# A change to a kernel

A Trainium2 kernel in raw Bass. Each change is traced through the code before it is run; then its result is given, and at the end why.

## The inputs

From the reference program:

~~~python
kernel_name = 'mk_gnn_resnorm_d4_gnn_r8_0a070f'
~~~

The reference program's inputs, by name, type and shape:

~~~text
x: float32 [1024, 512]
src: int32 [16384]
dst: int32 [16384]
L0_gnn_W: float32 [512, 512]
L0_gnn_b: float32 [512]
L0_gnn_diffusion_weights: float32 [4]
L1_gnn_W: float32 [512, 512]
L1_gnn_b: float32 [512]
L2_gnn_wc: float32 [512, 512]
L2_gnn_wn: float32 [512, 512]
L2_gnn_bias: float32 [512]
L3_gnn_Ws: float32 [8, 512, 64]
L3_gnn_Wb: float32 [8, 64]
L3_gnn_a_w: float32 [8, 128]
L3_gnn_a_b: float32 [8]
~~~

## The kernel

This version passes the check below. Parts that the changes do not touch are left out, as marked.

~~~python
from contextlib import ExitStack
import concourse.bass as bass
from concourse import mybir
# ... lines 4 to 9 stand in the diff
P = 128
N = 1024
D = 512
E = 16384
NT = N // P
KT = D // P
HALF = 512
H = 8
DH = D // H
STEPS = 3
EPS = 1e-5
SLOPE = 0.2
GROUP = 256
NG = E // GROUP
NC = GROUP // P
# ... lines 25 to 30 left out
WSCALE = 64.0
ASCALE = 1.0 / 32
EXACT = 2048.0
YW = 2 * (DH + 1)
OS = 9
VMAX, WXMAX = 3.5, 120.0
QMAX, QMIN = 8e6, 1e-30
LN16 = 2.772588722239781
CA = 2
HT = NT // 2 - 1
# ... lines 41 to 46 stand in the diff
    with ExitStack() as ctx:
        def sb(name, shape, dt):
            return ctx.enter_context(nc.sbuf_tensor(name, shape, dt))
        def sem(name):
            return ctx.enter_context(nc.semaphore(name))
        ps = ctx.enter_context(nc.psum_tensor("ps", [P, NT, HALF], F32))
        c32 = sb("c32", [P, NT, N], F32)
        cst = sb("cst", [P, NT, N], F16)
        cts = sb("cts", [P, NT, N], F16)
        adj = sb("adj", [P, NT, N], F16)
        xcur = sb("xcur", [P, NT, D], F32)
        acc = sb("acc", [P, NT, D], F32)
        ub = acc[:].rearrange("p a b -> p (a b)").rearrange("p (q v n) -> p q v n", q=2, v=2)
        xTs = sb("xTs", [P, 2, KT, N], F16)
        xT32 = xTs[:].rearrange("p v k n -> p (v k n)").bitcast(F32).rearrange("p (k n) -> p k n", k=KT)
        big = sb("big", [P, 4 * 2 * KT * D + 4 * NT * D], F16)
# ... lines 63 to 71 left out
        wx = cts[:].rearrange("p a b -> p (a b)").bitcast(F32).rearrange("p (a b) -> p a b", a=NT)
        SLOT = {"W0": 0, "W1": 1, "wc": 2, "wn": 3, "W3": 0}
        c_left = adj
# ... lines 75 to 91 stand in the diff
        ones16 = sb("ones16", [P, P], F16)
        ones_b = sb("ones_b", [1, P], F16)
        sel = sb("sel", [H, H + 1, P], F16)
        epsc = sb("epsc", [P, 1], F32)
# ... lines 96 to 108 left out
        row_i = sb("row_i", [NG, 2], I32)
        width = sb("width", [NG, 1], F32)
        top = sb("top", [NG, 1], F32)
# ... lines 112 to 120 stand in the diff
        f_flag = sb("f_flag", [1, 2], F32)
        iota_n = cflat[:, 0:N]
        oh_far = cflat[:, N:2 * N]
# ... lines 124 to 134 left out
        nan = sb("nan", [P, NT], F32)
        st = sb("st", [P, 2, 6], F32)
        mv = sb("mv", [P, 2, 2], F32)
        std = sb("std", [P, NT], F32)
        rstd = sb("rstd", [P, NT], F32)
        nmr = sb("nmr", [P, NT], F32)
        abT = sb("abT", [P, KT, VCOL + H], F32)
        wa = sb("wa", [P, 2, KT, VCOL + H], F16)
        wbc = sb("wbc", [P, KT], F32)
# ... lines 144 to 166 stand in the diff
        T, EX, PR = (tep[:, 2 * i:2 * i + 2, :] for i in range(3))
        oT = tep[0:DH + 1, 6, :]
        att = tep[:, 7, 0:HALF].rearrange("p (t d) -> p t d", d=DH)
# ... lines 170 to 173 left out
        S = Semaphores()
        def settle(pool):
            pool.wait_ge(S["const_ready"], 13)
# ... lines 177 to 192 left out
        def _(sp):
# ... lines 194 to 197 left out
            sp.dma_start(xT32, xT.rearrange("(k p) n -> p k n", p=P)).then_inc(S["xT_in"], 16)
            sp.dma_start(w0raw, W0.rearrange("(k p) n -> p k n", p=P)).then_inc(S["w_in0"], 16)
            sp.dma_start(b0f, b0.rearrange("(a d) -> a d", a=1)).then_inc(S["early_in"], 16)
            sp.dma_start(dwb[:], dw.rearrange("(a d) -> a d", a=1).broadcast_to([P, STEPS + 1])).then_inc(S["early_in"], 16)
            sp.dma_start(xcur[:], x.rearrange("(t p) d -> p t d", p=P)).then_inc(S["x_in"], 16)
# ... lines 203 to 208 stand in the diff
            flat = abT[:].rearrange("p k c -> p (k c)")
            for q in range(2):
                for u in range(2):
                    c0 = VCOL * u + q
                    sp.dma_start(flat[q * DH:(q + 1) * DH, c0:c0 + 3 * step + 1:step],
                                 aw.rearrange("(j q) (u p) -> q u p j", q=2, p=DH)[q, u],
                                 allow_slow_non_contiguous=True).then_inc(S["small_in"], 16)
            sp.wait_ge(S["h_done"], NT)
            for n, w in enumerate((W1T, wc, wn, W3, W3T)):
# ... lines 218 to 228 stand in the diff
            pool.iota(first_i[:, 1, :].rearrange("p (q two) -> p q two", two=2), [[-1, NQ], [0, 2]],
                      base=N - WIN0, channel_multiplier=0).then_inc(S["cols"], 1)
            pool.memset(zero[:], 0.0).then_inc(S["cols"], 1)
            pool.memset(id32[:], 0.0).then_inc(S["const_ready"], 1)
# ... lines 233 to 267 left out
            for layer in range(3):
                with pool.Fori(0, NT) as t:
                    pool.wait_ge(S["x_ready"], t + (layer * NT + 1))
                    settle(pool)
                    pool.tensor_tensor(cur[:, 1, 1, t, :], xcur[:, t, :], cur[:, 1, 0, t, :],
                                       ALU.subtract).then_inc(S["x_lo"], 1)
# ... lines 274 to 283 stand in the diff
                    pool.wait_ge(S["y_hi"], t + 1)
                    settle(pool)
                    pool.tensor_tensor(yh[:, t, 1], yf[:, i].rearrange("p h e d -> p h (e d)"), yh[:, t, 0],
                                       ALU.subtract).then_inc(S["y_lo"], 1)
# ... lines 288 to 294 stand in the diff
                    for q in range(2):
# ... lines 296 to 317 stand in the diff
                return act.activation(o, i, ACT.Copy, scale=scale, **kw)
            act.wait_ge(S["cols"], 3)
            for half in range(2):
                part = c32[:, half * (NT // 2):(half + 1) * (NT // 2), :].rearrange("p a n -> p (a n)")
                copy(part, zero[:].broadcast_to([P, NT // 2 * N])).then_inc(S["c32z"], 1)
# ... lines 323 to 337 left out
            def distances(i):
                if i >= 2:
                    act.wait_ge(S["lo_act"], i - 1)
                for c in range(QC):
                    act.activation(square[:, i % 2, c, :], iota_lo[:], ACT.Square,
                                   bias=chunks(nslo[:], mine[i])[:, c:c + 1]).then_inc(S["lo_square"], 1)
            def lo_hots(i):
# ... lines 345 to 348 left out
                act.activation(hot_lo[:, q % RING, :], square[:, i % 2].rearrange("p c n -> p (c n)"), ACT.Relu,
                               scale=-1.0, bias=1.0).then_inc(S["lo_act"], 1)
# ... lines 351 to 391 left out
            def z_hi(layer, t, i):
                if layer == 2:
                    act.wait_ge(S["uvc_done"], t + 1)
                    act.wait_ge(S["y_lo"], t + 1)
# ... lines 396 to 401 stand in the diff
                    act.wait_ge(S["z_done"], t + (layer * NT + 1))
                    copy(cur[:, 0, 0, t, :], ps[:, 4 + i, :], 1 / WSCALE).then_inc(S["z_hi"], 1)
            act.activation(std[:, 0:1], epsc[:], ACT.Sqrt).then_inc(S["warm"], 1)
            act.wait_ge(S["warm"], 1)
            for layer in range(3):
# ... lines 407 to 431 left out
                z_hi(layer, NT - 2, 0)
# ... lines 433 to 455 stand in the diff
                    act.wait_ge(S["u_done"], h + 1)
                    copy(ub[:, q], ps[:, 0:4, :].rearrange("p (v a) n -> p v (a n)", v=2)).then_inc(S["ub_ready"], 1)
                def exps(h, q, j):
# ... lines 459 to 461 left out
                    act.activation(EX[:, j % 2, :], T[:, j % 2, :], ACT.Exp,
                                   bias=vc[:, 1, bass.ds(j * H + h, 1)]).then_inc(S["e_ready"], 1)
# ... lines 464 to 468 left out
                with act.Fori(0, H // 2) as hp:
                    for q in range(2):
                        h = hp * 2 + q
                        for j in range(NT):
                            exps(h, q, j)
# ... lines 474 to 492 stand in the diff
            def three(bank, lhs, rhs, start=True, stop=True):
                for k in range(KT):
# ... lines 495 to 497 left out
            def part(bank, lhs, rhs, k, n, start=True, stop=True):
# ... lines 499 to 517 left out
            def h_part(t, k):
# ... lines 519 to 521 left out
                bank = ps[:, h_bank(t), :]
# ... lines 523 to 601 left out
            def attention_vectors():
                pe.wait_ge(S["w_in5"], 16)
                pe.wait_ge(S["small_in"], SMALL)
                for k in range(KT):
                    for j in range(KT):
                        mm(ps[:, 7, k * 64:k * 64 + VCOL + H], stage[:, 0, j, k * P:(k + 1) * P], abT[:, j, :],
                           start=j == 0, stop=j == KT - 1)
                for v in range(2):
# ... lines 610 to 615 stand in the diff
            for k in range(1, STEPS + 1):
# ... lines 617 to 635 left out
                if k == 1:
# ... lines 637 to 643 stand in the diff
                free(NT - 1)
                step(NT - 1, False)
            def per_tile(layer, products, before_last=None):
                pe.wait_ge(S["y_ready"], layer * NT + 6)
                products(0, 0)
                with pe.Fori(0, NT // 2 - 2) as r:
                    for i in (1, 0):
                        t = r * 2 + (2 - i)
                        transposes(layer, t + 1, 1 - i)
                        products(t, i)
                transposes(layer, NT - 2, 0)
                pe.wait_ge(S["xT_in2"], layer * NT + NT - 2)
                transposes(layer, NT - 1, 1)
                products(NT - 3, 1)
                if before_last is not None:
                    before_last()
                products(NT - 2, 0)
# ... lines 661 to 709 left out
            def products3(t, i):
                product(2, "W3", 4 + i, "wx_done", "wx_in", t + 1, t)
# ... lines 712 to 722 stand in the diff
                for half in range(2):
                    ins = three(ps[0:VCOL + H, 6 + half, :], lambda k: [wa[:, v, k, :] for v in range(2)],
# ... lines 725 to 748 stand in the diff
                ins.then_inc(S["w_done"], 1)
                with pe.Fori(0, H) as h:
# ... lines 751 to 779 left out
                with pe.Fori(0, H // 2) as hp:
                    for q in range(2):
# ... lines 782 to 791 left out
                                u_spread(h + 1)
# ... lines 793 to 827 stand in the diff
            dve.sem_inc(S["p_ready"], 2)
            dve.sem_inc(S["back_free"], 1)
            dve.sem_inc(S["z_lo"], 2)
            dve.sem_inc(S["alpha_in"], 2)
            dve.sem_inc(S["wx_in"], 2)
            dve.sem_inc(S["left_t"], 1)
# ... lines 834 to 843 stand in the diff
                links[0] += 1
                ins.then_inc(S["link"], 1)
                dve.wait_ge(S["link"], links[0])
# ... lines 847 to 1024 left out
            ts(flags[:, 1:2], f_flag[:, 1:2], EXACT, None, ALU.is_gt).then_inc(S["big_in"], 1)
            link(ts(abT[:], ps[:, 7, 0:256].rearrange("p (k c) -> p k c", c=64)[:, :, 0:VCOL + H], WSCALE, None, ALU.mult))
# ... lines 1027 to 1032 stand in the diff
                for i in range(2):
                    products_in1(r * 2 + i, i)
# ... lines 1035 to 1052 left out
            def total2(t):
                dve.wait_ge(S["gather2_done"], t + 1)
                stt(xcur[:, t, :], ps[:, t, :], gsc[:, bass.ds(t, 1)], xcur[:, t, :],
                    ALU.mult, ALU.add).then_inc(S["y_ready"], 1)
            norm_loop(2, total2)
            def wx_evict(t, i):
# ... lines 1059 to 1125 stand in the diff
                    ins.then_inc(S["glink"], 1)
                    dve.wait_ge(S["glink"], glinks[0])
# ... lines 1128 to 1174 left out
                def head_out(h):
# ... lines 1176 to 1184 left out
                    xs = xcur[:, :, bass.ds(h * DH, DH)]
# ... lines 1186 to 1195 left out
                            weights(h, j)
                        head_out(h)
# ... lines 1198 to 1259 stand in the diff
    from concourse.bass_utils import run_bass_kernel_spmd
# ... lines 1261 to 1278 left out
~~~

## The check

Each version is built for the chip and then run in the instruction-level simulator with its race detector on. The run must end, and the outputs must be finite and agree with the reference within bounds. A version can fail by a data race, a semaphore race, a deadlock, NaN or inf, wrong values, a read of memory that it has not written, or a refusal by the build. The simulator fills memory that was never written with NaN and refuses most reads of bytes that still belong to an earlier tile.

## Change 1, to the kernel above

~~~diff
--- before.py
+++ after.py
@@ -4,6 +4,7 @@
 from concourse.alu_op_type import AluOpType as ALU
 F32 = mybir.dt.float32
 F16 = mybir.dt.float16
+BF16 = mybir.dt.bfloat16
 I32 = mybir.dt.int32
 ACT = mybir.ActivationFunctionType
 AX = mybir.AxisListType.X
@@ -41,6 +42,13 @@
 VCOL = 32
 BSCALE = 64.0
 BASE_IN, LO_IN, HI_IN, REL_IN, F_LO_IN, NEG_IN, PLACE_IN, BAD_IN, F_KEY_IN = range(3, 12)
+BIG = 2.0 ** 40
+HALVES = H // 4
+CZ, AHEAD = 4, 4
+DENSE_BANK = (6, 7, 0, 1, 2, 3, 4, 5, 6, 7, 0, 1, 6, 7, 0, 1)
+DENSE_BEFORE = {8: 0, 9: 1, 10: 2, 11: 3, 12: 8, 13: 9, 14: 10, 15: 11}
+EARLY = 4
+LAST_BANKS = ((0, 3), (3, 6), (6, NT))
 def window(q):
     return q + WIN0
 def build(nc, x, xT, src, dst, W0, b0, dw, W1T, b1, wc, wn, b2, W3, W3T, b3, b3T, aw, ab, out):
@@ -75,17 +83,18 @@
         ct_left = acc[:].rearrange("p a b -> p (a b)").bitcast(F16).rearrange("p (a n) -> p a n", a=NT)
         y0 = 2 * KT * D
         yh = big[:, y0:y0 + NT * 2 * H * YW].rearrange("p (t v h n) -> p t v h n", t=NT, v=2, h=H)
-        yq = [b.rearrange("p (t v n) -> p t v n", t=NT, v=2) for b in
-              (big[:, 0:NT * 2 * YW], big[:, y0 + NT * 2 * H * YW:y0 + NT * 2 * (H + 1) * YW])]
         yf = acc[:].rearrange("p a b -> p (a b)")[:, 0:2 * H * YW].rearrange(
             "p (q h e d) -> p q h e d", q=2, h=H, e=2)
-        cz = (adj, ct_left)
-        xflat = xTs[:].rearrange("p v k n -> p (v k n)").bitcast(F32)
-        uf = xflat[:, 0:2 * N].rearrange("p (q n) -> p q n", q=2)
-        uf0 = acc[:].rearrange("p a b -> p (a b)")[:, 2 * H * YW:2 * H * YW + N]
+        xT16 = xTs[:].rearrange("p v k n -> p (v k n)").rearrange("p (a n) -> p a n", a=NT)
+        cz = (adj, ct_left, xT16, cts)
+        uf = big[:, 0:2 * KT * D].bitcast(F32).rearrange("p (q n) -> p q n", q=2)
         OW = OS * (DH + 1)
-        comb = xflat[:, 2 * N:2 * N + 2 * OW].rearrange("p (q t d) -> p q t d", q=2, t=OS)
-        attf = xflat[:, 2 * N + 2 * OW:2 * N + 2 * OW + D].rearrange("p (t d) -> p t d", d=DH)
+        cfree = c32[:].rearrange("p a n -> p (a n)")
+        dense_end = NT * H * (DH + 1)
+        dense = cfree[:, 0:dense_end].rearrange("p (t h d) -> p t h d", t=NT, h=H)
+        above = cfree[:, dense_end:dense_end + AHEAD * N // 2].bitcast(BF16).rearrange("p (b n) -> p b n", b=AHEAD)
+        comb = cfree[:, dense_end + AHEAD * N // 2:dense_end + AHEAD * N // 2 + 2 * OW].rearrange(
+            "p (q t d) -> p q t d", q=2, t=OS)
         iota_lo = sb("iota_lo", [P, P], F16)
         id32 = sb("id32", [P, P], F32)
         id16 = sb("id16", [P, P], F16)
@@ -112,9 +121,10 @@
         base = sb("base", [NG, 1], F32)
         first_i = sb("first_i", [1, 3, NG], I32)
         zero = sb("zero", [P, 1], F32)
-        nslo = sb("nslo", [P, NG, NC], F32)
-        key16 = sb("key16", [P, NG, NC], F16)
-        lo16 = sb("lo16", [P, NG, NC], F16)
+        early = sb("early", [P, 2 * NG * NC], F32)
+        nslo = early[:, 0:NG * NC].rearrange("p (g c) -> p g c", c=NC)
+        key16 = early[:, NG * NC:3 * NG * NC // 2].bitcast(F16).rearrange("p (g c) -> p g c", c=NC)
+        lo16 = early[:, 3 * NG * NC // 2:2 * NG * NC].bitcast(F16).rearrange("p (g c) -> p g c", c=NC)
         far = spare[:, 3 * D:3 * D + NC * NG].rearrange("p (g c) -> p g c", c=NC)
         far_at = sb("far_at", [P, 2], F32)
         flags = sb("flags", [1, 4], I32)
@@ -144,23 +154,27 @@
         abc = sb("abc", [H, 1], F32)
         crow = sb("crow", [H, 3], F32)
         vc = sb("vc", [P, 2, NT * H], F32)
+        uT = vc[0:H * NT].rearrange("p a n -> p (a n)")
         wxh = xTs[:].rearrange("p v k n -> p (v k n)").bitcast(F32)[:, 0:2 * NT * (DH + 1)].rearrange(
             "p (q t d) -> p q t d", q=2, t=NT)
         rden = sb("rden", [P, 2, 4], F32)
-        nv = sb("nv", [P, NT, H], F32)
+        vb = sb("vb", [P, NT, H], F32)
+        uc = sb("uc", [P, H, NT], F32)
+        abb = sb("abb", [P, H], F32)
+        crowb = sb("crowb", [P, H], F32)
+        u_rows = nc.dram_tensor("u_rows", (H, N), F32).ap()
         qc = sb("qc", [P, H, OS], F32)
         rdf = sb("rdf", [P, 2, OS], F32)
         ln16 = sb("ln16", [P, 1], F32)
-        st8 = sb("st8", [P, NT, 12], F32)
+        st8 = early[:, 0:18 * NT].rearrange("p (t s) -> p t s", t=NT)
         mv8 = sb("mv8", [P, NT, 2], F32)
-        mcol = sb("mcol", [P, NT, H], F32)
+        mcol = uc[:].rearrange("p h t -> p (h t)").rearrange("p (t h) -> p t h", t=NT)
         wm = sb("wm", [P, NT], F32)
         lim = sb("lim", [P, 4], F32)
         rows = tep[0:H]
         zrow, mrow, _, _, z0, vrow, qrow = (rows[:, i, :] for i in range(7))
         urow = rows[:, 2:4, :]
         wrow = qrow
-        usf = rows[:, 7, :].bitcast(F16).rearrange("p (v n) -> p v n", v=2)
         seen, most = tep[:, 2, :], tep[:, 3, :]
         us = adj[0:H].rearrange("p a b -> p (a b)")[:, 0:4 * N].rearrange(
             "p (v a n) -> p v a n", v=2, a=2)
@@ -203,6 +217,7 @@
             for i, b in enumerate((b1, b2, b3)):
                 sp.dma_start(bb[:, i, :], b.rearrange("(a d) -> a d", a=1).broadcast_to([P, D])).then_inc(S["small_in"], 16)
             sp.dma_start(wbc[:], b3T).then_inc(S["small_in"], 16)
+            sp.dma_start(abb[:], ab.rearrange("(a h) -> a h", a=1).broadcast_to([P, H])).then_inc(S["small_in"], 16)
             sp.dma_start(abc[:], ab.rearrange("(h a) -> h a", a=1)).then_inc(S["small_in"], 16)
             sp.wait_ge(S["const_ready"], 10)
             step = VCOL + H + 2
@@ -218,11 +233,17 @@
                 if n >= 2:
                     sp.wait_ge(S["w_lo"], n - 1)
                 sp.dma_start(stage[:, n % 2], w.rearrange("(k p) n -> p k n", p=P)).then_inc(S[f"w_in{n + 1}"], 16)
+            sp.wait_ge(S["uT_in"], 1)
+            sp.dma_start(u_rows.rearrange("h (t p) -> (h t) p", p=P), uT).then_inc(S["u_kept"], 16)
+            sp.wait_ge(S["u_kept"], 16)
+            sp.wait_ge(S["wx_done"], NT)
+            for h in range(2):
+                sp.dma_start(uf[:, h], u_rows[h:h + 1].broadcast_to([P, N])).then_inc(S[f"uf_in{h}"], 16)
             for t in range(NT):
                 sp.wait_ge(S["out_odd" if t % 2 else "out_even"], t // 2 + 1)
                 sp.dma_start(out.rearrange("(t p) d -> t p d", p=P)[t], xcur[:, t, :]).then_inc(S["out_done"], 16)
             sp.wait_ge(S["out_done"], 16 * NT)
-        SMALL = 16 * 9
+        SMALL = 16 * 10
         @block.gpsimd
         def _(pool):
             pool.iota(row_i[:, 0:1], [[0, 1]], base=0, channel_multiplier=1).then_inc(S["cols"], 1)
@@ -274,10 +295,6 @@
                     if layer < 2:
                         pool.tensor_tensor(xcur[:, t, :], xcur[:, t, :], bb[:, layer, :],
                                            ALU.add).then_inc(S["xb_ready"], 1)
-                if layer == 1:
-                    pool.wait_ge(S["gather1_done"], NT)
-                    for t in range(NT):
-                        pool.tensor_scalar(cst[:, t, :], cst[:, t, :], -1.0, None, ALU.mult).then_inc(S["neg_ready"], 1)
             with pool.Fori(0, NT // 2) as r:
                 for i in range(2):
                     t = r * 2 + i
@@ -288,7 +305,7 @@
             pool.wait_ge(S["mode"], 1)
             with pool.If(flag(pool, 2)):
                 pool.wait_ge(S["wx_in"], NT + 2)
-                pool.wait_ge(S["uf_ready"], 2)
+                pool.wait_ge(S["uv_done"], 1)
                 pool.memset(wxh[:, :, :, DH:DH + 1], 1.0).then_inc(S["ones_wxh"], 1)
                 pool.wait_ge(S["ones_wxh"], 1)
                 with pool.Fori(0, H // 2) as hp:
@@ -296,22 +313,6 @@
                         h = hp * 2 + q
                         pool.wait_ge(S["back_done"], h + 1)
                         pool.tensor_copy(wxh[:, q, :, 0:DH], wx[:, :, bass.ds(h * DH, DH)]).then_inc(S["wxh_ready"], 1)
-            with pool.Else():
-                def attend(h, q):
-                    pool.wait_ge(S["att_in"], h + 2)
-                    pool.wait_ge(S["den_ready"], h * 2 + 2)
-                    settle(pool)
-                    pool.tensor_tensor(attf, comb[:, q, 0:NT, 0:DH],
-                                       rdf[:, q, 0:NT].unsqueeze(2).broadcast_to([P, NT, DH]),
-                                       ALU.mult).then_inc(S["att_ready"], 1)
-                    pool.wait_ge(S["att_ready"], h + 1)
-                    settle(pool)
-                    xs = xcur[:, :, bass.ds(h * DH, DH)]
-                    pool.tensor_tensor(xs, xs, attf, ALU.add).then_inc(S["att_in"], 1)
-                with pool.Fori(0, H // 2 - 1) as hp:
-                    for q in range(2):
-                        attend(hp * 2 + q, q)
-                attend(H - 2, 0)
         @block.scalar
         def _(act):
             def copy(o, i, scale=1.0, **kw):
@@ -396,6 +397,9 @@
                     for e, f in enumerate((1.0, SLOPE)):
                         act.activation(yf[:, i, :, e, DH], ps[:, 2 + i, VCOL:VCOL + H], ACT.Exp, scale=f / WSCALE,
                                        bias=ln16[:]).then_inc(S["exp_in"], 1)
+                    if isinstance(t, int) and t == NT - 1:
+                        act.wait_ge(S["uc_in"], NT)
+                        act.activation(qc[:, :, 0:NT], uc[:], ACT.Exp, scale=1 - SLOPE).then_inc(S["q_in"], 1)
                     act.wait_ge(S["y_ready3"], t + 1)
                     copy(yh[:, t, 0], yf[:, i].rearrange("p h e d -> p h (e d)")).then_inc(S["y_hi"], 1)
                 else:
@@ -433,23 +437,10 @@
                 if layer < 2:
                     z_hi(layer, NT - 1, 1)
             act.sem_inc(S["e_ready"], 2)
-            act.wait_ge(S["uv_in"], 1)
-            act.activation(qrow, z0, ACT.Exp, scale=1 - SLOPE).then_inc(S["q_row"], 1)
-            def uf_evict(h, q):
-                act.wait_ge(S["uf_done"], h + 1)
-                act.wait_ge(S["cz_ready"], h * NT + NT)
-                copy(uf[:, q], ps[:, 0:2, :].rearrange("p a n -> p (a n)")).then_inc(S["uf_ready"], 1)
-            def y_head(h, q):
-                act.wait_ge(S["head_done"], h + 1)
-                copy(yq[q], yh[:, :, :, bass.ds(h, 1), :].rearrange("p t v h n -> p t v (h n)")).then_inc(S["yq_ready"], 1)
-            act.wait_ge(S["uf_done"], 1)
-            copy(uf0, ps[:, 0:2, :].rearrange("p a n -> p (a n)")).then_inc(S["uf_ready"], 1)
             z_hi(2, NT - 1, 1)
-            act.wait_ge(S["wx_done"], NT)
-            uf_evict(1, 1)
+            act.wait_ge(S["uT_done"], 1)
+            copy(uT, ps[0:H * NT, 2, 0:P]).then_inc(S["uT_in"], 1)
             act.wait_ge(S["y_lo"], NT + 2)
-            y_head(0, 0)
-            y_head(1, 1)
             act.wait_ge(S["mode"], 1)
             with act.If(flag(act, 2)):
                 def u_copy(h, q):
@@ -474,19 +465,42 @@
                             if j == 3:
                                 u_copy(h + 1, 1 - q)
                         o_evict(h)
+                act.activation(std[:, 0:1], epsc[:], ACT.Sqrt).then_inc(S["warm"], 1)
+                act.wait_ge(S["warm"], 3)
+                act.wait_ge(S["mv8_in"], NT)
+                act.activation(std[:], mv8[:, :, 1], ACT.Sqrt, bias=epsc[:]).then_inc(S["std8"], 1)
+                act.wait_ge(S["scale8"], 1)
+                for t in range(0, NT, 2):
+                    act.activation(xcur[:, t, :], xcur[:, t, :], ACT.Identity, bias=nmr[:, t:t + 1], scale=rstd[:, t:t + 1]).then_inc(S["out_even"], 1)
             with act.Else():
-                with act.Fori(0, H // 2 - 1) as hp:
-                    for q in range(2):
-                        h = hp * 2 + q
-                        uf_evict(h + 2, q)
-                        y_head(h + 2, q)
-            act.activation(std[:, 0:1], epsc[:], ACT.Sqrt).then_inc(S["warm"], 1)
-            act.wait_ge(S["warm"], 3)
-            act.wait_ge(S["mv8_in"], NT)
-            act.activation(std[:], mv8[:, :, 1], ACT.Sqrt, bias=epsc[:]).then_inc(S["std8"], 1)
-            act.wait_ge(S["scale8"], 1)
-            for t in range(0, NT, 2):
-                act.activation(xcur[:, t, :], xcur[:, t, :], ACT.Identity, bias=nmr[:, t:t + 1], scale=rstd[:, t:t + 1]).then_inc(S["out_even"], 1)
+                act.activation(std[:, 0:1], epsc[:], ACT.Sqrt).then_inc(S["warm"], 1)
+                def dense_evict(i):
+                    act.wait_ge(S["dense_done"], i + 1)
+                    copy(dense[:, i // 2, i % 2 * 4:i % 2 * 4 + 4, :].rearrange("p h d -> p (h d)"),
+                         ps[:, DENSE_BANK[i], 0:4 * (DH + 1)]).then_inc(S["dense_act"], 1)
+                evicted = 0
+                for h in range(H):
+                    act.wait_ge(S[f"uf_in{h % 2}"], 16 * (h // 2 + 1))
+                    for j in range(NT):
+                        n = h * NT + j
+                        if n >= AHEAD:
+                            act.wait_ge(S["cz_ready"], n - AHEAD + 1)
+                        act.activation(above[:, n % AHEAD, :], uf[:, h % 2], ACT.Relu, scale=BIG,
+                                       bias=vb[:, j, h:h + 1]).then_inc(S["above_in"], 1)
+                        if n % 3 == 2 and evicted < 2 * NT:
+                            dense_evict(evicted)
+                            evicted += 2
+                    if h + 2 < H:
+                        act.wait_ge(S["above_in"], (h + 1) * NT)
+                        act.dma_start(uf[:, h % 2], u_rows[h + 2:h + 3].broadcast_to([P, N])).then_inc(S[f"uf_in{h % 2}"], 16)
+                act.wait_ge(S["warm"], 3)
+                for b, (t0, t1) in enumerate(LAST_BANKS):
+                    act.wait_ge(S["mv8_in"], t1)
+                    act.activation(std[:, t0:t1], mv8[:, t0:t1, 1], ACT.Sqrt, bias=epsc[:]).then_inc(S["std8"], 1)
+                    act.wait_ge(S["scale8"], b + 1)
+                    for t in range(t0 + t0 % 2, t1, 2):
+                        act.activation(xcur[:, t, :], xcur[:, t, :], ACT.Identity, bias=nmr[:, t:t + 1],
+                                       scale=rstd[:, t:t + 1]).then_inc(S["out_even"], 1)
         @block.tensor
         def _(pe):
             mm = pe.matmul
@@ -610,6 +624,10 @@
                     for j in range(KT):
                         ins = mm(ps[0:H, 7, 256:257], abT[:, j, VCOL * v:VCOL * v + H], wbc[:, j:j + 1],
                                  start=v == 0 and j == 0, stop=v == 1 and j == KT - 1)
+                for v in range(2):
+                    for j in range(KT):
+                        ins = mm(ps[:, 7, 264:264 + H], wbc[:, j:j + 1].broadcast_to([P, P]), abT[:, j, VCOL * v:VCOL * v + H],
+                                 start=v == 0 and j == 0, stop=v == 1 and j == KT - 1)
                 pe.transpose(ps[0:1, 7, 320:320 + P], far_at[:, 1:2], id32[:]).then_inc(S["wa_done"], 1)
             pe.wait_ge(S["h_lo"], NT)
             pe.wait_ge(S["h_hi"], NT)
@@ -637,7 +655,7 @@
                     pe.wait_ge(S["inv_r"], 1)
                 elif k == STEPS:
                     pe.wait_ge(S["wa_lo"], 1)
-                    pe.wait_ge(S["crow_r"], 1)
+                    pe.wait_ge(S["crow_r"], 2)
                     pe.wait_ge(S["big_in"], 1)
                     transposes(0, 0, 0)
                     transposes(0, 1, 1)
@@ -712,11 +730,6 @@
                 pe.wait_ge(S["nv_in"], t + 1)
                 pe.wait_ge(S["exp_in"], t * 2 + 2)
                 three(ps[:, 2 + i, 0:VCOL + H], cols(xTs, t), lambda k: [wa[:, v, k, :] for v in range(2)]).then_inc(S["uvc_done"], 1)
-            def uf_spread(h):
-                for a in range(2):
-                    for v in range(2):
-                        ins = mm(ps[:, a, :], sel[:, h, :], usf[:, v, a * HALF:(a + 1) * HALF], start=v == 0, stop=v == 1)
-                ins.then_inc(S["uf_done"], 1)
             def scores_rows():
                 pe.wait_ge(S["xT_in2"], 3 * NT)
                 pe.wait_ge(S["y_ready"], 3 * NT)
@@ -725,24 +738,37 @@
                                 lambda k: [xTs[:, v, k, half * HALF:(half + 1) * HALF] for v in range(2)])
                 ins.then_inc(S["uv_done"], 1)
             pe.wait_ge(S["wa_lo"], 1)
-            per_tile(2, products3, scores_rows)
-            pe.wait_ge(S["usf_in"], 2)
-            uf_spread(0)
+            def dense_part(i, j):
+                t, half = i // HALVES, i % HALVES
+                for v in range(2):
+                    ins = mm(ps[:, DENSE_BANK[i], 0:4 * (DH + 1)], cst[:, j, t * P:(t + 1) * P],
+                             yh[:, j, v, 4 * half:4 * half + 4, DH + 1:YW],
+                             start=j == 0 and v == 0, stop=j == NT - 1 and v == 1)
+                if j == NT - 1:
+                    ins.then_inc(S["dense_done"], 1)
+            def pad(bank):
+                mm(ps[:, bank, 2 * YW:3 * YW], sel[:, H, :], sel[:, 0:2, 0:DH + 1], start=True, stop=True)
+            per_tile(2, products3)
             products3(NT - 1, 1)
-            pe.wait_ge(S["uf_ready"], 1)
-            uf_spread(1)
-            pe.wait_ge(S["q_row"], 1)
-            pe.wait_ge(S["nv_in"], NT - 1 + 2)
-            pe.wait_ge(S["exp_in"], 2 * (NT - 1) + 2)
-            for t in range(NT):
-                ins = pe.transpose(ps[:, 2, t * H:(t + 1) * H], qrow[:, t * P:(t + 1) * P], id32[0:H, 0:H])
-            ins.then_inc(S["q_done"], 1)
+            pad(7)
+            for j in range(NT - 1):
+                pe.wait_ge(S["y_hi"], j + 1)
+                pe.wait_ge(S["y_lo"], j + 3)
+                for i in range(EARLY):
+                    dense_part(i, j)
+            pe.wait_ge(S["uc_in"], NT)
+            pe.wait_ge(S["nv_in"], NT + 2)
+            pe.transpose(ps[0:H * NT, 2, 0:P], uc[:].rearrange("p h t -> p (h t)"), id32[:]).then_inc(S["uT_done"], 1)
             pe.wait_ge(S["lim_in"], 1)
             pe.transpose(ps[0:1, 3, P:2 * P], lim[:, 0:1], id32[:]).then_inc(S["lim_done"], 1)
+            pe.wait_ge(S["y_hi"], NT)
+            pe.wait_ge(S["y_lo"], NT + 2)
+            for i in range(EARLY):
+                dense_part(i, NT - 1)
             pe.wait_ge(S["mode"], 1)
             with pe.If(flag(pe, 2)):
+                scores_rows()
                 pe.wait_ge(S["wx_in"], NT + 2)
-                pe.wait_ge(S["uf_ready"], 2)
                 pe.wait_ge(S["w_row"], 1)
                 for j in range(NT):
                     ins = pe.transpose(ps[:, 0, j * H:(j + 1) * H], wrow[:, j * P:(j + 1) * P], id32[0:H, 0:H])
@@ -793,35 +819,34 @@
                         back(h)
             with pe.Else():
                 pe.wait_ge(S["wx_in"], NT + 2)
-                pe.wait_ge(S["uv_in"], 1)
-                for b in (4, 7):
-                    mm(ps[:, b, 2 * YW:3 * YW], sel[:, H, :], usf[:, 0, 0:YW], start=True, stop=True)
-                pe.wait_ge(S["y_lo"], NT + 2)
-                pe.wait_ge(S["y_hi"], NT)
-                pe.wait_ge(S["neg_ready"], NT)
-                pe.wait_ge(S["q_in"], 1)
-                def head(h, q, following):
-                    if following:
-                        pe.wait_ge(S["uf_ready"], h + 2)
-                        uf_spread(h + 2)
-                    pe.wait_ge(S["cz_ready"], h * NT + 3 * NT)
-                    pe.wait_ge(S["comb_ready"], h * 2 + 2)
-                    pe.wait_ge(S["yq_ready"], h + 1)
+                pe.wait_ge(S["uT_in"], 1)
+                pad(4)
+                for i in range(EARLY, 2 * NT):
+                    if i in DENSE_BEFORE:
+                        pe.wait_ge(S["dense_act" if i % 2 == 0 else "dense_dve"], DENSE_BEFORE[i] // 2 + 1)
+                    for j in range(NT):
+                        dense_part(i, j)
+                def head(h):
+                    q = h % 2
+                    pe.wait_ge(S["cz_ready"], (h + 1) * NT)
+                    if h == 0:
+                        pe.wait_ge(S["dense_act"], 4)
+                        pe.wait_ge(S["dense_dve"], 3)
+                    elif h == 1:
+                        pe.wait_ge(S["dense_act"], 7)
+                        pe.wait_ge(S["dense_dve"], 7)
+                    else:
+                        pe.wait_ge(S["comb_ready"], 2 * (h - 1))
                     for t in range(NT):
                         o = ps[:, 2 + 3 * q + t // 3, t % 3 * YW:(t % 3 + 1) * YW]
                         for j in range(NT):
                             for v in range(2):
-                                mm(o, cz[q][:, j, t * P:(t + 1) * P], yq[q][:, j, v, :],
-                                   start=j == 0 and v == 0, stop=False)
-                            for v in range(2):
-                                ins = mm(o[:, DH + 1:YW], cst[:, j, t * P:(t + 1) * P], yq[q][:, j, v, DH + 1:YW],
-                                         start=False, stop=j == NT - 1 and v == 1)
-                    ins.then_inc(S["head_done"], 1)
-                with pe.Fori(0, H // 2 - 1) as hp:
-                    for q in range(2):
-                        head(hp * 2 + q, q, True)
-                head(H - 2, 0, False)
-                head(H - 1, 1, False)
+                                ins = mm(o, cz[h % CZ][:, j, t * P:(t + 1) * P], yh[:, j, v, h, :],
+                                         start=j == 0 and v == 0, stop=j == NT - 1 and v == 1)
+                        if t == NT - 1 or h == H - 1 and t % 3 == 2:
+                            ins.then_inc(S["head_done"], 1)
+                for h in range(H):
+                    head(h)
         @block.vector
         def _(dve):
             stt, ts, tt = dve.scalar_tensor_tensor, dve.tensor_scalar, dve.tensor_tensor
@@ -834,10 +859,6 @@
             dve.sem_inc(S["y_lo"], 2)
             dve.sem_inc(S["nv_in"], 2)
             dve.sem_inc(S["exp_in"], 4)
-            dve.sem_inc(S["cz_ready"], 2 * NT)
-            dve.sem_inc(S["comb_ready"], 4)
-            dve.sem_inc(S["att_in"], 2)
-            dve.sem_inc(S["head_done"], 2)
             dve.sem_inc(S["most_free"], 1)
             links = [0]
             def link(ins):
@@ -1027,6 +1048,7 @@
             link(dve.tensor_copy(wa[:, 0], abT[:]))
             tt(wa[:, 1], abT[:], wa[:, 0], ALU.subtract).then_inc(S["wa_lo"], 1)
             tt(crow[:, 0:1], ps[0:H, 7, 256:257], abc[:], ALU.add).then_inc(S["crow_r"], 1)
+            tt(crowb[:], ps[:, 7, 264:264 + H], abb[:], ALU.add).then_inc(S["crow_r"], 1)
             norm_loop(0, total0, products_in1)
             products_in1(1, 1)
             with dve.Fori(1, NT // 2) as r:
@@ -1059,67 +1081,47 @@
                 dve.wait_ge(S["wx_done"], t + 1)
                 stt(wx[:, t, :], ps[:, 4 + i, :], 1 / WSCALE, bb[:, 2, :], ALU.mult, ALU.add).then_inc(S["wx_in"], 1)
                 dve.wait_ge(S["exp_in"], t * 2 + 6)
-                ts(nv[:, t, :], ps[:, 2 + i, VCOL:VCOL + H], -1 / WSCALE, None, ALU.mult).then_inc(S["nv_in"], 1)
+                stt(uc[:, :, bass.ds(t, 1)].rearrange("p h a -> p (h a)"), ps[:, 2 + i, 0:H], 1 / WSCALE, crowb[:],
+                    ALU.mult, ALU.add).then_inc(S["uc_in"], 1)
+                ts(vb[:, t, :], ps[:, 2 + i, VCOL:VCOL + H], BIG / WSCALE, None, ALU.mult).then_inc(S["nv_in"], 1)
                 dve.wait_ge(S["wx_in"], t + 3)
                 tt(yf[:, i, :, :, 0:DH], wx[:, t, :].rearrange("p (h d) -> p h d", h=H).unsqueeze(2).broadcast_to([P, H, 2, DH]),
                    yf[:, i, :, :, DH:DH + 1].broadcast_to([P, H, 2, DH]), ALU.mult).then_inc(S["y_ready3"], 1)
                 dve.tensor_reduce(wm[:, bass.ds(t, 1)], wx[:, t, :], AX, ALU.max, apply_absolute_value=True).then_inc(S["wm_in"], 1)
-            def mask(h, q, j, u=None):
-                if j == 0:
-                    dve.wait_ge(S["uf_ready"], h + 1)
-                    dve.wait_ge(S["head_done"], h + 1)
-                stt(cz[q][:, j, :], uf[:, q] if u is None else u, nv[:, j, bass.ds(h, 1)], c32[:, j, :],
-                    ALU.is_gt, ALU.mult).then_inc(S["cz_ready"], 1)
-            with dve.Fori(0, NT // 2 - 1) as r:
+            uv = ps[:, 6:8, :].rearrange("p a n -> p (a n)")
+            with dve.Fori(0, NT // 2) as r:
                 for i in range(2):
                     wx_evict(r * 2 + i, i)
-            uv = ps[:, 6:8, :].rearrange("p a n -> p (a n)")
-            dve.wait_ge(S["uv_done"], 1)
-            ts(z0, uv[0:H], 1 / WSCALE, crow[:, 0:1], ALU.mult, ALU.add).then_inc(S["uv_in"], 1)
-            dve.wait_ge(S["uv_in"], 1)
-            dve.tensor_copy(usf[:, 0], z0).then_inc(S["usf_in"], 1)
-            dve.wait_ge(S["usf_in"], 1)
-            tt(usf[:, 1], z0, usf[:, 0], ALU.subtract).then_inc(S["usf_in"], 1)
-            wx_evict(NT - 2, 0)
-            dve.wait_ge(S["nv_in"], NT + 1)
-            mask(0, 0, 0, uf0)
-            mask(0, 0, 1, uf0)
-            wx_evict(NT - 1, 1)
+            dve.memset(qc[:, :, NT:OS], 1.0).then_inc(S["qz"], 1)
             dve.wait_ge(S["wm_in"], NT)
             dve.wait_ge(S["nv_in"], NT + 2)
             dve.tensor_reduce(lim[:, 1:2], wm[:], AX, ALU.max).then_inc(S["lim_a"], 1)
-            dve.tensor_reduce(lim[:, 2:3], nv[:].rearrange("p t h -> p (t h)"), AX, ALU.max, apply_absolute_value=True).then_inc(S["lim_a"], 1)
-            mask(0, 0, 2, uf0)
+            dve.tensor_reduce(lim[:, 2:3], vb[:].rearrange("p t h -> p (t h)"), AX, ALU.max, apply_absolute_value=True).then_inc(S["lim_a"], 1)
             dve.wait_ge(S["lim_a"], 2)
             ts(lim[:, 0:1], lim[:, 1:2], 1 / WXMAX, None, ALU.mult).then_inc(S["lim_a"], 1)
-            dve.wait_ge(S["q_done"], 1)
-            dve.memset(qc[:, :, NT:OS], 1.0).then_inc(S["qz"], 1)
-            dve.tensor_copy(qc[:, :, 0:NT], ps[:, 2, 0:NT * H].rearrange("p (t h) -> p h t", h=H)).then_inc(S["q_in"], 1)
-            mask(0, 0, 3, uf0)
             dve.wait_ge(S["lim_a"], 3)
-            stt(lim[:, 0:1], lim[:, 2:3], 1 / VMAX, lim[:, 0:1], ALU.mult, ALU.max).then_inc(S["lim_a"], 1)
+            stt(lim[:, 0:1], lim[:, 2:3], 1 / (VMAX * BIG), lim[:, 0:1], ALU.mult, ALU.max).then_inc(S["lim_a"], 1)
             dve.wait_ge(S["q_in"], 1)
             dve.wait_ge(S["qz"], 1)
+            dve.wait_ge(S["lim_a"], 4)
             dve.tensor_reduce(lim[:, 1:2], qc[:].rearrange("p h t -> p (h t)"), AX, ALU.max).then_inc(S["lim_a"], 1)
             dve.tensor_reduce(lim[:, 3:4], qc[:].rearrange("p h t -> p (h t)"), AX, ALU.min).then_inc(S["lim_a"], 1)
-            mask(0, 0, 4, uf0)
             dve.wait_ge(S["lim_a"], 6)
             stt(lim[:, 0:1], lim[:, 1:2], 1 / QMAX, lim[:, 0:1], ALU.mult, ALU.max).then_inc(S["lim_a"], 1)
             ts(lim[:, 2:3], lim[:, 3:4], QMIN, None, ALU.is_lt).then_inc(S["lim_a"], 1)
-            mask(0, 0, 5, uf0)
             dve.wait_ge(S["lim_a"], 8)
             stt(lim[:, 0:1], lim[:, 2:3], 2.0, lim[:, 0:1], ALU.mult, ALU.max).then_inc(S["lim_in"], 1)
-            mask(0, 0, 6, uf0)
             dve.wait_ge(S["lim_done"], 1)
             link(dve.tensor_reduce(lim[0:1, 1:2], ps[0:1, 3, P:2 * P], AX, ALU.max))
             link(stt(lim[0:1, 2:3], f_flag[:, 1:2], 1 / EXACT, lim[0:1, 1:2], ALU.mult, ALU.max))
             ts(flags[:, 2:3], lim[0:1, 2:3], 1.0, None, ALU.is_gt).then_inc(S["mode"], 1)
-            mask(0, 0, NT - 1, uf0)
             dve.wait_ge(S["mode"], 1)
             with dve.If(flag(dve, 2)):
                 dve.wait_ge(S["y_lo"], NT + 2)
-                dve.wait_ge(S["yq_ready"], 2)
-                dve.wait_ge(S["q_in"], 1)
+                dve.wait_ge(S["u_kept"], 16)
+                dve.wait_ge(S["uv_done"], 1)
+                ts(z0, uv[0:H], 1 / WSCALE, crow[:, 0:1], ALU.mult, ALU.add).then_inc(S["uv_in"], 1)
+                dve.wait_ge(S["uv_in"], 1)
                 glinks = [0]
                 def glink(ins):
                     glinks[0] += 1
@@ -1198,62 +1200,110 @@
                 dve.wait_ge(S["att_added"], H)
                 for t in range(NT):
                     dve.bn_stats(st8[:, t, 0:6], xcur[:, t, 0:D - DH]).then_inc(S["st8_in"], 1)
+                for t in range(NT):
+                    dve.bn_stats(st8[:, t, 6:12], xcur[:, t, D - DH:D]).then_inc(S["st8_in"], 1)
+                dve.drain()
+                for t in range(NT):
+                    dve.bn_aggr(mv8[:, t, :], st8[:, t, 0:12]).then_inc(S["mv8_in"], 1)
+                dve.wait_ge(S["std8"], 1)
+                link(dve.reciprocal(rstd[:], std[:]))
+                link(tt(rstd[:], rstd[:], nan[:], ALU.add))
+                stt(nmr[:], mv8[:, :, 0], -1.0, rstd[:], ALU.mult, ALU.mult).then_inc(S["scale8"], 1)
+                dve.wait_ge(S["scale8"], 1)
+                for t in range(1, NT, 2):
+                    ts(xcur[:, t, :], xcur[:, t, :], rstd[:, t:t + 1], nmr[:, t:t + 1], ALU.mult, ALU.add).then_inc(S["out_odd"], 1)
             with dve.Else():
-                def combine(h, q, n):
+                def mask(h, j):
+                    n = h * NT + j
+                    if j == 0 and h >= CZ:
+                        dve.wait_ge(S["head_done"], h - CZ + 1)
+                    dve.wait_ge(S["above_in"], n + 1)
+                    tt(cz[h % CZ][:, j, :], above[:, n % AHEAD, :], cst[:, j, :], ALU.min).then_inc(S["cz_ready"], 1)
+                def dense_evict(i):
+                    dve.wait_ge(S["dense_done"], i + 1)
+                    dve.tensor_copy(dense[:, i // 2, i % 2 * 4:i % 2 * 4 + 4, :].rearrange("p h d -> p (h d)"),
+                                    ps[:, DENSE_BANK[i], 0:4 * (DH + 1)]).then_inc(S["dense_dve"], 1)
+                def combine(h):
+                    q = h % 2
                     o = ps[:, 2 + 3 * q:5 + 3 * q, 0:3 * YW].rearrange("p a (b d) -> p a b d", b=3)
                     c = comb[:, q].rearrange("p (a b) d -> p a b d", a=3)
-                    if n == 0:
-                        dve.wait_ge(S["head_done"], h + 3)
-                        dve.wait_ge(S["att_in"], h + 1)
-                        qh = qc[:, bass.ds(h, 1), :].rearrange("p o (a b) -> p (o a) b", a=3)
-                        tt(c, o[:, :, :, 0:DH + 1], qh.unsqueeze(3).broadcast_to([P, 3, 3, DH + 1]),
-                           ALU.mult).then_inc(S["comb_ready"], 1)
-                    if n == 1:
-                        dve.wait_ge(S["comb_ready"], h * 2 + 5)
-                        tt(c, c, o[:, :, :, DH + 1:YW], ALU.subtract).then_inc(S["comb_ready"], 1)
-                    if n == 2:
-                        dve.wait_ge(S["comb_ready"], h * 2 + 6)
-                        ts(rdf[:, q], comb[:, q, :, DH], 1e-37, None, ALU.max).then_inc(S["den_ready"], 1)
-                    if n == 3:
-                        dve.wait_ge(S["den_ready"], h * 2 + 1)
-                        dve.reciprocal(rdf[:, q], rdf[:, q]).then_inc(S["den_ready"], 1)
+                    qh = qc[:, h, :].rearrange("p (a b) -> p a b", a=3)
+                    dve.wait_ge(S["head_done"], h + 1)
+                    if h >= 2:
+                        dve.wait_ge(S["att_in"], 2 * (h - 1))
+                    tt(c, o[:, :, :, 0:DH + 1], qh.unsqueeze(3).broadcast_to([P, 3, 3, DH + 1]),
+                       ALU.mult).then_inc(S["comb_ready"], 1)
+                    dve.wait_ge(S["comb_ready"], 2 * h + 1)
+                    tt(c, c, o[:, :, :, DH + 1:YW], ALU.subtract).then_inc(S["comb_ready"], 1)
+                    dve.wait_ge(S["comb_ready"], 2 * h + 2)
+                    full = comb[:, q, 0:NT, :]
+                    tt(full, full, dense[:, :, h, :], ALU.add).then_inc(S["den_ready"], 1)
+                    dve.wait_ge(S["den_ready"], 3 * h + 1)
+                    ts(rdf[:, q, 0:NT], comb[:, q, 0:NT, DH], 1e-37, None, ALU.max).then_inc(S["den_ready"], 1)
+                    dve.wait_ge(S["den_ready"], 3 * h + 2)
+                    dve.reciprocal(rdf[:, q, 0:NT], rdf[:, q, 0:NT]).then_inc(S["den_ready"], 1)
+                    dve.wait_ge(S["den_ready"], 3 * h + 3)
+                    part = comb[:, q, 0:NT, 0:DH]
+                    tt(part, part, rdf[:, q, 0:NT].unsqueeze(2).broadcast_to([P, NT, DH]), ALU.mult).then_inc(S["att_in"], 1)
+                    dve.wait_ge(S["att_in"], 2 * h + 1)
+                    xs = xcur[:, :, h * DH:(h + 1) * DH]
+                    tt(xs, xs, part, ALU.add).then_inc(S["att_in"], 1)
+                def last_part(b):
+                    h, q = H - 1, (H - 1) % 2
+                    t0, t1 = LAST_BANKS[b]
+                    n = t1 - t0
+                    o = ps[:, 2 + 3 * q + b, 0:n * YW].rearrange("p (t d) -> p t d", t=n)
+                    c = comb[:, q, t0:t1, :]
+                    dve.wait_ge(S["head_done"], H + b)
+                    link(tt(c, o[:, :, 0:DH + 1], qc[:, h, t0:t1].unsqueeze(2).broadcast_to([P, n, DH + 1]), ALU.mult))
+                    link(tt(c, c, o[:, :, DH + 1:YW], ALU.subtract))
+                    link(tt(c, c, dense[:, t0:t1, h, :], ALU.add))
+                    link(ts(rdf[:, q, t0:t1], c[:, :, DH], 1e-37, None, ALU.max))
+                    link(dve.reciprocal(rdf[:, q, t0:t1], rdf[:, q, t0:t1]))
+                    part = c[:, :, 0:DH]
+                    link(tt(part, part, rdf[:, q, t0:t1].unsqueeze(2).broadcast_to([P, n, DH]), ALU.mult))
+                    xs = xcur[:, t0:t1, h * DH:(h + 1) * DH]
+                    link(tt(xs, xs, part, ALU.add))
+                    for t in range(t0, t1):
+                        dve.bn_stats(st8[:, t, 12:18], xcur[:, t, D - DH:D]).then_inc(S["st8_in"], 1)
+                    dve.drain()
+                    for t in range(t0, t1):
+                        dve.bn_aggr(mv8[:, t, :], st8[:, t, :]).then_inc(S["mv8_in"], 1)
+                def last_norm(b):
+                    t0, t1 = LAST_BANKS[b]
+                    dve.wait_ge(S["std8"], b + 1)
+                    link(dve.reciprocal(rstd[:, t0:t1], std[:, t0:t1]))
+                    link(tt(rstd[:, t0:t1], rstd[:, t0:t1], nan[:, t0:t1], ALU.add))
+                    stt(nmr[:, t0:t1], mv8[:, t0:t1, 0], -1.0, rstd[:, t0:t1], ALU.mult, ALU.mult).then_inc(S["scale8"], 1)
+                    dve.wait_ge(S["scale8"], b + 1)
+                    for t in range(t0 + (t0 + 1) % 2, t1, 2):
+                        ts(xcur[:, t, :], xcur[:, t, :], rstd[:, t:t + 1], nmr[:, t:t + 1], ALU.mult, ALU.add).then_inc(S["out_odd"], 1)
                 dve.wait_ge(S["y_lo"], NT + 2)
-                dve.wait_ge(S["cz_ready"], 3 * NT)
-                for j in range(NT):
-                    mask(1, 1, j)
-                with dve.Fori(0, H // 2 - 1) as hp:
-                    for q in range(2):
-                        h = hp * 2 + q
+                dve.wait_ge(S["uvc_done"], NT)
+                evicted = 1
+                for h in range(CZ):
+                    for j in range(NT):
+                        mask(h, j)
+                        if (h * NT + j) % 3 == 2 and evicted < 2 * NT:
+                            dense_evict(evicted)
+                            evicted += 2
+                for h in range(H - 2):
+                    combine(h)
+                    if h + CZ < H:
                         for j in range(NT):
-                            mask(h + 2, q, j)
-                            if j < 4:
-                                combine(h, q, j)
-                for n in range(4):
-                    combine(H - 2, 0, n)
-                dve.wait_ge(S["att_in"], H + 1)
+                            mask(h + CZ, j)
                 for t in range(NT):
-                    dve.bn_stats(st8[:, t, 0:6], xcur[:, t, 0:D - DH]).then_inc(S["st8_in"], 1)
-                for n in range(4):
-                    combine(H - 1, 1, n)
-                dve.wait_ge(S["den_ready"], 2 * H)
-                last = comb[:, 1, 0:NT, 0:DH]
-                tt(last, last, rdf[:, 1, 0:NT].unsqueeze(2).broadcast_to([P, NT, DH]), ALU.mult).then_inc(S["last_in"], 1)
-                dve.wait_ge(S["last_in"], 1)
-                xs = xcur[:, :, D - DH:D]
-                tt(xs, xs, last, ALU.add).then_inc(S["last_in"], 1)
-                dve.drain()
-            for t in range(NT):
-                dve.bn_stats(st8[:, t, 6:12], xcur[:, t, D - DH:D]).then_inc(S["st8_in"], 1)
-            dve.drain()
-            for t in range(NT):
-                dve.bn_aggr(mv8[:, t, :], st8[:, t, :]).then_inc(S["mv8_in"], 1)
-            dve.wait_ge(S["std8"], 1)
-            link(dve.reciprocal(rstd[:], std[:]))
-            link(tt(rstd[:], rstd[:], nan[:], ALU.add))
-            stt(nmr[:], mv8[:, :, 0], -1.0, rstd[:], ALU.mult, ALU.mult).then_inc(S["scale8"], 1)
-            dve.wait_ge(S["scale8"], 1)
-            for t in range(1, NT, 2):
-                ts(xcur[:, t, :], xcur[:, t, :], rstd[:, t:t + 1], nmr[:, t:t + 1], ALU.mult, ALU.add).then_inc(S["out_odd"], 1)
+                    dve.bn_stats(st8[:, t, 0:6], xcur[:, t, 0:D - 2 * DH]).then_inc(S["st8_in"], 1)
+                combine(H - 2)
+                dve.wait_ge(S["att_in"], 2 * (H - 1))
+                for t in range(NT):
+                    dve.bn_stats(st8[:, t, 6:12], xcur[:, t, D - 2 * DH:D - DH]).then_inc(S["st8_in"], 1)
+                last_part(0)
+                last_norm(0)
+                last_part(1)
+                last_part(2)
+                last_norm(1)
+                last_norm(2)
 def kernel(**inputs):
     import numpy as np
     import concourse.bacc as bacc
~~~

### Trace

1. The diff in order.
   - Constants: BF16, `BIG`, `CZ=4`, `AHEAD=4`, the dense bank tables, `LAST_BANKS`.
   - Views: `yq`, `uf0`, `attf` go. `cz` gets four buffers. `uf` moves into `big`. `dense`, `above` and `comb` are cut from c32. `nslo`, `key16`, `lo16` and `st8` share `early`. `uT` is cut from `vc`. `uc`, `vb`, `abb`, `crowb` and DRAM `u_rows` are new.
   - SP: an `abb` load, the `u_rows` store and `uf` loads.
   - Pool: the negation of cst and `attend` are removed.
   - ACT: `qc` from `uc`, the `uT` copy, Relu into `above`, even dense evictions, the norm by parts.
   - PE: `crowb` product, dense products, `pad`, a new `head`.
   - DVE: initial increments dropped; `uc`/`vb`; `mask` by min; `combine`, `last_part`, `last_norm`.

2. Sizes. `dense` is 8·8·65 = 4160 floats. `above` adds 4·1024/2 = 2048, giving 6208. `comb` adds 2·9·65 = 1170, giving 7378 of c32's 8192. `uf` is 4096 F16, or 2·1024 floats, ending where `yh` starts (y0 = 4096). `early` is 256 floats: 128 for `nslo`, 64 and 64 for the F16 parts; `st8` takes 144. SBUF use falls, since `st8` and `mcol` became views.

3. Algebra. `cz = min(Relu(BIG·(u+v)), count)` replaces `is_gt` times count. The result is q·Σcz·y1 − Σcz·y2 + Σcst·y2, with `dense` using the `DH+1:YW` half of `yh` and cst now positive. This matches the old use of negated cst, whose sum was subtracted. `lim` divides the maximum of `vb` by VMAX·BIG, consistent with vb's BIG factor.

4. Path of u. `uc` flattens to (h t), so the transpose gives row h·8+t; `u_rows.rearrange("h (t p) -> (h t) p")` has the same order. ACT copies after `uT_done`, SP stores after `uT_in`, waits `u_kept`, then `wx_done` ≥ 8, so W3 in slot 0 of `big` is no longer read when `uf` lands. Reloading h+2 waits `above_in` ≥ (h+1)·8, which covers every ACT read of that half. Each `uf_in` semaphore has one transfer in flight at a time. Closed.

5. `crowb`: the stationary operand is wbc broadcast, so every output partition gets the same bias dot product; `abb` is the tenth small load and SMALL is 160. DVE writes it, PE waits `crow_r` ≥ 2, and DVE later waits on PE work. Closed.

6. Dense banks. i=0..3 use 6, 7, 0, 1; i=4..7 use 2 to 5; 8 to 11 repeat 6, 7, 0, 1; 12 to 15 repeat again. i=8 waits `dense_act` ≥ 1 (i=0 evicted), i=13 waits `dense_dve` ≥ 5 (i=1,3,5,7,9), i=14 waits act ≥ 6 (i=10). Head 0 in banks 2–4 waits act ≥ 4 and dve ≥ 3, covering i=4,5,6. Head 1 in 5–7 waits 7 and 7, covering 7, 12, 13. The early parts interleave only across different banks. The pad occupies columns 260:390 beside the dense 0:260; as the Trainium skill's PSUM page states, `first_mm` clears bits and not data, so the pad survives.

7. Could the evictions deadlock? ACT evicts 0 at n=2, 8 at n=14, 12 at n=20, 14 at n=23; DVE evicts 1 at n=2 and 15 at n=23, all within 32 masks. At n=20 ACT needs dense 12, hence act ≥ 5, reached at n=14, and dense 11, hence dve ≥ 2, reached at n=5. ACT leads DVE by at most four. The counts meet.

8. Buffers under `cz`. acc holds `yf`, and xTs feeds uvc; DVE waits `y_lo` ≥ NT+2 and `uvc_done` ≥ NT first. cts holds wx, whose reduction is covered by `wm_in`. Reuse for h ≥ 4 waits `head_done` ≥ h−3. These close.

9. `qc`: ACT waits `uc_in` ≥ 8 at t=7. DVE reaches that increment after `exp_in` ≥ 20, which ACT has already given with the four initial counts, so there is no cycle. DVE waits `q_in` and `qz` before the reductions.

10. The DVE tail. For h=0..5 `combine(h)` ends with
   `tt(xs, xs, part, ALU.add).then_inc(S["att_in"], 1)`, with no wait after. For h=0..3 masks follow; for h=4 `combine(5)` follows. For h=5, h+CZ = 9, so no mask follows. The next instruction is
   `dve.bn_stats(st8[:, t, 0:6], xcur[:, t, 0:D - 2 * DH])`.
   `combine(5)` writes xcur columns 320:384 for all eight tiles; the statistics read 0:384. Is there a wait for `att_in` ≥ 12 between? `combine(5)` itself waited `att_in` ≥ 8 at entry and 11 before the add. The next wait on it is inside `combine(6)`, `2 * (h - 1)` = 10, and then 14, both after the eight reads. No drain stands there either.

11. Does queue order close it? The Trainium skill's Vector page says that the pipeline flush between ops does not make a same-engine read-after-write safe, and that a semaphore or one intervening op removes the stale reads it measured. The first `bn_stats` is directly behind the add, with no op between. Elsewhere the same tail does guard the dependence: `dve.wait_ge(S["att_in"], 2 * (H - 1))` precedes the statistics on 384:448, and `last_part` uses `link` around its add. So the read of 320:384 is unordered on every schedule.

12. Remaining tail. `bn_aggr` follows `drain`. Even tiles 0,2 / 4 / 6 on ACT and odd 1 / 3,5 / 7 on DVE cover the outputs in SP's order. `mv8_in` reaches 3, 6, 8, matching ACT's waits.

13. Weighing. Buffers, banks and counts close, as do the new u path and the eviction order. The unclosed place is `combine(5)`'s write of xcur against the first `bn_stats` group, present on every Else run. The forecast is a data race reported on xcur; the doubt left is whether the detector treats back-to-back Vector instructions as unordered, and the kernel's many same-engine waits point that way.

Verdict before the run: it fails with a data race (chance of passing: 17 in 100).

### Result

The version failed with a data race.

~~~text
RaceCondition: Single-core race (core 0)
READ(xcur) without proper synchronization with prior op WRITE(xcur) which is DVE instruction #530, but this READ is only synchronized with DVE instructions through #529.
Prior Instruction I-8752 : DVE TensorTensor wait:S[att_in]>=11 out=[dt.float32@xcur_set+320:[[4096, 128], [512, 8], [1, 64]]] in=[dt.float32@xcur_set+320:[[4096, 128], [512, 8], [1, 64]], dt.float32@c32_set+6793:[[8192, 128], [65, 8], [1, 64]]] op=AluOpType.add  update:S[att_in]++1
Current Instruction I-8753 : DVE BNStats out=[dt.float32@early_set:[[256, 128], [1, 6]]] in=[dt.float32@xcur_set:[[4096, 128], [1, 384]]]  update:S[st8_in]++1
~~~

## Trying a fix

Step 10 found this fault. I-8752 is the add of `combine(5)` on xcur columns 320:384, waiting `att_in` ≥ 11; I-8753 is the first `bn_stats`, reading 0:384. A wait for that add's own increment, `att_in` 12 = 2 * (H - 2), is missing.

~~~diff
--- before.py
+++ after.py
@@ -1293,4 +1293,5 @@
                         for j in range(NT):
                             mask(h + CZ, j)
+                dve.wait_ge(S["att_in"], 2 * (H - 2))
                 for t in range(NT):
                     dve.bn_stats(st8[:, t, 0:6], xcur[:, t, 0:D - 2 * DH]).then_inc(S["st8_in"], 1)
~~~

Six calls of `combine` give twelve increments of `att_in`, so the wait is met without later work and cannot deadlock. It orders all writes to columns 0:384 before the eight reads. Columns 384:448 have the wait for 14, and `last_part` links its add. What remains is a fault hidden behind the first: the first `st8` write into `early`, or the values at the end. The printed tail closes, so passing is likely. Chance of passing: 85 in 100.

The patched version deadlocked.

~~~text
DeadlockException: Deadlock detected!
simulate(): machine quiescent with 21 timeline(s) still parked — deadlock:
  core 0 I-1541: parked on SemWait { wait: SyncWait { sync_type: semaphore, id: 179, ant_name: Some("mv8_in"), wait_mode: sem_ge_imm, wait_value: Some(3), wait_reg: None }, receive_overhead_ns: 8 }
  core 0 I-1543: parked on DeviceAcquire { device: Engine { engine: Activation, component: WAIT_STAGE }, role: OTHER, parts: DeviceParts { mask: 65535, mode: 0 } }
  core 0 I-1544: parked on DeviceAcquire { device: Engine { engine: Activation, component: WAIT_STAGE }, role: OTHER, parts: DeviceParts { mask: 65535, mode: 0 } }
  core 0 I-1546: parked on DeviceAcquire { device: Engine { engine: Activation, component: WAIT_STAGE }, role: OTHER, parts: DeviceParts { mask: 65535, mode: 0 } }
[cut]
~~~

### A second try, on top of the first

The first fault is gone; a second one that it hid now shows. The cut message has ACT parked on `mv8_in` ≥ 3, the wait for `last_part(0)`. `link` adds to the Python count `links[0]` at build time and waits for that total. Change 1 moved the final norm into the branches, so the If body now builds two `link` calls, on the reciprocal and on the add of `nan`. At run time the Else body skips both increments, yet its first `link` in `last_part(0)` waits for a total that includes them: two too many. DVE stops there, before `bn_aggr`. A repair can start the Else body from the count held on entry to the If. Saving and restoring the count does so whatever the left-out lines of the If body link, and keeps both branches' norms.

~~~diff
--- before.py
+++ after.py
@@ -1117,4 +1117,5 @@
             ts(flags[:, 2:3], lim[0:1, 2:3], 1.0, None, ALU.is_gt).then_inc(S["mode"], 1)
             dve.wait_ge(S["mode"], 1)
+            link_base = links[0]
             with dve.If(flag(dve, 2)):
                 dve.wait_ge(S["y_lo"], NT + 2)
@@ -1214,4 +1215,5 @@
                     ts(xcur[:, t, :], xcur[:, t, :], rstd[:, t:t + 1], nmr[:, t:t + 1], ALU.mult, ALU.add).then_inc(S["out_odd"], 1)
             with dve.Else():
+                links[0] = link_base
                 def mask(h, j):
                     n = h * NT + j
~~~

Each branch now waits for the links made before the If plus its own, so every `link` in `last_part` and `last_norm` waits for exactly its own increment. No emitted instruction of the If body changes, and no printed `link` follows the Else body. `mv8_in` then reaches 3, 6 and 8, and `head_done` 8, 9 and 10. The risk left is the tail past the first link, not yet run, and the final values. Chance of passing: 87 in 100.

The patched version passed the check.

The patched version passed, so both cures hold in the run: the wait for 12 removed the race, and the restored count let `last_part` go on. It was not run on a chip. The price is that the first statistics wait for the add's completion. The If body was not shown to run. The first forecast's "The printed tail closes" is false: the `link` totals did not. The second cause's "two too many" assumes that no left-out line of the If body calls `link`.

## Why change 1 failed

The rule for the first fault comes from the message and the Trainium skill's Vector page: queue order and the pipeline flush do not make a same-engine read-after-write safe; a completed semaphore wait does. Before the change, `dve.wait_ge(S["att_in"], H + 1)` stood before these statistics. With two initial counts and one per head, it covered heads 0 to 6.

The rule for the second: a counter kept in Python runs through both branches when the code is built, while the semaphore counts only the branch taken. Before the change, the final norm's `link` calls stood once, after both branches, and the If body used its own counter, `glinks`.

Harm on a chip from the race is unclear. The page measured stale data in a writer's last columns, and says that one intervening op removes it. Here the one back-to-back read takes tile 0, the first 64 of the writer's 512 elements per partition. No chip run is shown.

The trace in hindsight. The forecast was right. Steps 10 and 11 decided it, and the result settles step 13's doubt about back-to-back Vector instructions.

Step 13's "Buffers, banks and counts close" is false. The trace followed the named semaphores but not `links[0]`, which the If branch raises while the code is built. The race hid this until the first try ran. Step 12's "`mv8_in` reaches 3, 6, 8" was false too: in that run it did not reach 3, and it does so only in the patched version, with the count restored.

Step 10's "10, and then 14" skips the wait for 13 inside `combine(6)`; all three come after the eight reads.

To carry over. For each read of bytes that an earlier instruction of the same engine wrote, check that a wait for that write's completion, or a drain, stands between; where the reader follows a loop, check this for the loop's last trip too. When two runtime branches share a wait counter kept in Python, check what each branch adds to it.
